# A change to a kernel

A Trainium2 kernel in raw Bass. Each change is traced through the code before it is run; then its result is given, and at the end why.

## The inputs

From the reference program:

~~~python
kernel_name = 'mk_adj_resnorm_d4_adj_r2_e7fe7d'
~~~

The reference program's inputs, by name, type and shape:

~~~text
x: float32 [2048, 256]
adj: float32 [2048, 2048]
L0_gnn_W_sa: float32 [256, 256]
L0_gnn_a_sa: float32 [1, 512]
L0_gnn_W_gcnb: float32 [256, 256]
L0_gnn_b_gcnb: float32 [256]
L0_gnn_Wa: float32 [1, 512]
L0_gnn_ba: float32 [1]
L0_gnn_Wb: float32 [1, 512]
L0_gnn_bb: float32 [1]
L1_gnn_W: float32 [8, 256, 32]
L1_gnn_b: float32 [8, 32]
L2_gnn_W: float32 [256, 256]
L2_gnn_b: float32 [256]
L3_gnn_W: float32 [256, 256]
L3_gnn_b: float32 [256]
~~~

## The kernel

This version passes the check below. Parts that the changes do not touch are left out, as marked.

~~~python
import math
from contextlib import ExitStack
import concourse.bass as bass
from concourse import mybir
F32 = mybir.dt.float32
F16 = mybir.dt.float16
ALU = mybir.AluOpType
ACT = mybir.ActivationFunctionType
P = 128
CI = 512
LN_EPS = 1e-5
DEN_EPS = 1e-5
DEG_EPS = 1e-8
SLOPE = 0.01
E_EXP = 15
W_EXP = 6
HI, LO = 0, 1
PARTS = ((HI, HI), (HI, LO), (LO, HI))
def build(nc, x, adj, W_sa, a_sa, W_gcnb, b_gcnb, Wa, ba, Wb, bb, W1, b1, W2, b2, W3, b3, out):
    N, D = x.shape
    T = N // P
    K = D // P
    C = N // CI
    TC = CI // P
    HALF = T // 2
    RING = 2 * TC
    XS = 2 * TC
    HEADS = W1.shape[0]
    LAYERS = 3
    STEPS = LAYERS * C
    HW = D + 2
    U, ONE, V = D, D + 2, D + 2
    GW = D + 4
    with ExitStack() as ctx:
        def sb(name, shape, dt=F32):
            return ctx.enter_context(nc.sbuf_tensor(name, shape, dt))
        def sem(name):
            return ctx.enter_context(nc.semaphore(name))
        adjT = sb("adjT", [P, C, T, CI], F16)
        rows = sb("rows", [P, TC * N])
        adj_in = rows[:, :].rearrange("p (s n) -> p s n", s=TC)
        xs = rows[:, :].bitcast(F16).rearrange("p (l h t d) -> p l h t d", l=2, h=2, t=T)
        x_in = sb("x_in", [P, XS, D])
        v = x_in[:, TC:XS, :]
        w_raw = v.rearrange("p (l k) n -> p l k n", k=K)
        xT = sb("xT", [P, 2, K, P])
        x32 = sb("x32", [P, T, D])
        hs = sb("hs", [P, 2, T, HW], F16)
        gs = sb("gs", [P, 2, T, GW], F16)
        sl = sb("sl", [P, N])
        YT = sl[:, 0:K * CI].bitcast(F16).rearrange("p (h k n) -> p h k n", h=2, k=K)
        products = sl[:, 0:2 * K * D].rearrange("p (k d) -> p k d", d=D)
        lr = sb("lr", [P, TC, CI])
        er = sb("er", [P, RING, 2, CI], F16)
        adj16 = er[:, 0:TC, :, :].rearrange("p s h n -> p (s h n)").rearrange("p (s n) -> p s n", s=2)
        a_bc = lr[:, 2, :]
        w1_raw = lr[:, 3, :].rearrange("p (k n) -> p k n", k=K)
        wH = sb("wH", [P, K, HW])
        wG = sb("wG", [P, K, GW])
        wL = sb("wL", [P, LAYERS, 2, K, D], F16)
        bias = sb("bias", [P, 1 + LAYERS, D])
        bab = sb("bab", [P, 2])
        ident = sb("ident", [P, P])
        ident16 = sb("ident16", [P, P], F16)
        sl_col = sb("sl_col", [P, TC])
        srs = sb("srs", [P, 2, T])
        row_eps = sb("row_eps", [P, T])
        top = sb("top", [P, 2])
        vab = sb("vab", [P, T, 2])
        scale = sb("scale", [P, LAYERS, T])
        zscale = sb("zscale", [P, LAYERS, T])
        bscale = sb("bscale", [P, LAYERS, T])
        btmp = sb("btmp", [P, D])
        half = sb("half", [P, D])
# ... lines 75 to 80 left out
        ps = ctx.enter_context(nc.psum_tensor("ps", [P, 8, CI], F32))
        X_BANK, S_BANK = 6, 7
        TOP_BANK = X_BANK
        XA = TC
        Z_BANK = 4
        def blocks(part):
            return ps[:, TC + part, :].bitcast(F16).rearrange("p (r n) -> p r n", n=P)
        def h_bank(t):
            return 2 * (t % 2)
        def g_bank(t):
            return h_bank(t) + 1
        def wt(l):
            return ps[:, X_BANK if l == 1 else S_BANK, :].rearrange("p (k n) -> p k n", k=K)
        def y(c, it):
            return x_in[:, bass.ds((c % 2) * TC + it, 1), :]
        def gates(c):
            return ab[:, bass.ds((c % 2) * TC, TC), :]
        x_loaded = [sem(f"x_loaded{i}") for i in range(XS)]
        adj_loaded = [sem(f"adj_loaded{i}") for i in range(TC)]
        sa_weights = sem("sa_weights")
        gcn_weights = sem("gcn_weights")
        bab_loaded = sem("bab_loaded")
        square_weights = sem("square_weights")
        w1_loaded = sem("w1_loaded")
        biases_loaded = sem("biases_loaded")
        ident_ready = sem("ident_ready")
        tables_ready = sem("tables_ready")
# ... lines 108 to 112 left out
        w_transposed = sem("w_transposed")
        w_hi = sem("w_hi")
        w_split = sem("w_split")
        x_transposed = sem("x_transposed")
        xT_copied = sem("xT_copied")
        x_kept = sem("x_kept")
        adj_cast = sem("adj_cast")
        adj_transposed = sem("adj_transposed")
        act_copied = sem("act_copied")
        dve_copied = sem("dve_copied")
        hg_done = sem("hg_done")
        hg_copied = sem("hg_copied")
        hg_split = sem("hg_split")
        sl_done = sem("sl_done")
        sl_copied = sem("sl_copied")
        eps_ready = sem("eps_ready")
# ... lines 129 to 154 left out
        x_t = x.rearrange("(t p) d -> t p d", p=P)
        adj_t = adj.rearrange("(t p) n -> t p n", p=P)
        out_p = out.rearrange("(c t p) d -> c p t d", p=P, t=2)
        def split_step(s, layers=LAYERS):
            layer = s // C
            if not isinstance(layer, int):
                layer = layer.with_bounds(min_val=0, max_val=layers - 1)
            return layer, s % C
        def row(v1):
            return v1.rearrange("(a n) -> a n", a=1)
        DVE_SLOT = 2
        ACT_RELUS = T - T // TC
        def act_relus(jt):
            return jt + 1 - (jt + TC - DVE_SLOT) // TC
        SUM_AT, TANH_AT, NORM_AT, HI_AT, LO_AT = 1, 4, 5, 9, 10
        AGG_AT, GATE_AT, GATED_AT = RING - 1, RING + 2, RING + 3
        GATE_0_AT, GATED_0_AT = 1, 3
        block = ctx.enter_context(nc.Block())
        @block.sync
        def _(sp):
            def load_x(t):
                if t >= XS:
                    sp.wait_ge(x_transposed, t - XS + 1)
                    sp.wait_ge(x_kept, t - XS + 1)
                sp.dma_start(x_in[:, t % XS, :], x_t[t]).then_inc(x_loaded[t % XS], 16)
            def load_adj(c, it, behind=True):
                t = c * TC + it
                if behind:
                    sp.wait_ge(adj_cast, 2 * (t - TC + 1))
                sp.dma_start(adj_in[:, it, :], adj_t[t]).then_inc(adj_loaded[it], 16)
            load_x(0)
            sp.dma_start(a_bc, a_sa.broadcast_to([P, 2 * D])).then_inc(sa_weights, 16)
            sp.dma_start(wG[:, :, 0:D], W_gcnb.rearrange("(k p) e -> p k e", p=P)).then_inc(gcn_weights, 16)
            load_x(1)
            for t in range(T // 2):
                for tx in range(2 * t + 2, min(2 * t + 4, T)):
                    load_x(tx)
                load_adj(t // TC, t % TC, t >= TC)
            with sp.Fori(C // 2, C) as c:
                for it in range(TC):
                    load_adj(c, it)
            sp.wait_ge(x_transposed, T)
            sp.wait_ge(x_kept, T)
            for l, w in ((1, W2), (2, W3)):
                sp.dma_start(w_raw[:, l - 1], w.rearrange("(k p) i -> p k i", p=P)).then_inc(square_weights, 16)
            for t in range(0, T, 2):
                sp.wait_ge(xn_ready, LAYERS * T + t + 2)
                sp.dma_start(out_p[t // 2], x32[:, t:t + 2, :]).then_inc(stored, 16)
            sp.wait_ge(stored, 16 * (T // 2))
        @block.gpsimd
        def _(pool):
            nc.gpsimd.memset(ident[:, :], 0.0).then_inc(ident_ready, 1)
            pool.wait_ge(ident_ready, 1)
            nc.gpsimd.affine_select(out=ident[:, :], in_=ident[:, :], compare_op=ALU.not_equal, fill=1.0,
                                    base=0, pattern=[[-1, P]], channel_multiplier=1).then_inc(ident_ready, 1)
            pool.wait_ge(ident_ready, 2)
            nc.gpsimd.tensor_copy(ident16[:, :], ident[:, :]).then_inc(ident_ready, 1)
            nc.gpsimd.memset(half[:, :], 0.5)
            nc.gpsimd.memset(minus_half[:, :], -0.5)
            nc.gpsimd.memset(hs[:, HI, :, D:D + 1], 1.0)
            nc.gpsimd.memset(gs[:, HI, :, ONE:ONE + 1], 1.0)
            nc.gpsimd.memset(gs[:, HI, :, ONE + 1:GW], 0.0)
            nc.gpsimd.memset(gs[:, LO, :, ONE:GW], 0.0)
            nc.gpsimd.memset(scale[:, 0:2, :], 1.0)
            nc.gpsimd.memset(zscale[:, 0:2, :], 2.0 ** -W_EXP)
            nc.gpsimd.memset(bscale[:, 0:1, :], 1.0)
            nc.gpsimd.memset(bscale[:, 2:3, :], 1.0).then_inc(tables_ready, 1)
            pool.wait_ge(tables_ready, 1)
            with pool.Fori(0, T // XS) as r:
                for i in range(XS):
                    pool.wait_ge(x_loaded[i], 16 * (r + 1))
                    nc.gpsimd.tensor_tensor(x32[:, bass.ds(r * XS + i, 1), :], x_in[:, i:i + 1, :],
                                            half[:, :].rearrange("p (o d) -> p o d", o=1), ALU.add
                                            ).then_inc(x_kept, 1)
            for k in range(K):
                pool.dma_start(w1_raw[:, k, :].rearrange("p (h e) -> p h e", h=HEADS),
                               W1[:, k * P:(k + 1) * P, :].rearrange("h p e -> p h e")).then_inc(w1_loaded, 16)
            for n, b in enumerate((b_gcnb, b1.rearrange("h e -> (h e)"), b2, b3)):
                pool.dma_start(bias[:, n, :], row(b).broadcast_to([P, D])).then_inc(biases_loaded, 16)
            pool.wait_ge(biases_loaded, 16 * (1 + LAYERS))
            pool.sem_inc(bias_added, 1)
            def inverse_root(count, a, b):
                pool.wait_ge(var_ready, count)
                nc.gpsimd.tensor_tensor(rs[:, a:b], rs[:, a:b], minus_half[:, a:b], ALU.pow).then_inc(rs_ready, 1)
            def add_bias(n, l, t):
                pool.wait_ge(split_ready, n + 1)
                pool.wait_ge(bias_added, n + 1)
                nc.gpsimd.tensor_tensor(btmp[:, :], bias[:, bass.ds(l + 1, 1), :],
                                        bscale[:, bass.ds(l, 1), bass.ds(t, 1)].broadcast_to([P, 1, D]),
                                        ALU.mult).then_inc(bias_temp, 1)
                pool.wait_ge(bias_temp, n + 1)
                nc.gpsimd.tensor_tensor(x32[:, bass.ds(t, 1), :], x32[:, bass.ds(t, 1), :], btmp[:, :],
                                        ALU.add).then_inc(bias_added, 1)
            with pool.Fori(0, C - 1) as c:
                inverse_root(c + 1, 0, TC)
                for it in range(TC):
                    add_bias(c * TC + it, 0, c * TC + it)
            pool.wait_ge(xb_read, C)
            nc.gpsimd.tensor_tensor(scale[:, 2, :], scale[:, 2, :], minus_half[:, :], ALU.pow
                                    ).then_inc(dis_ready, 1)
            inverse_root(C, 0, TC)
            for it in range(TC):
                add_bias((C - 1) * TC + it, 0, (C - 1) * TC + it)
            with pool.Fori(0, STEPS - C) as s:
                l, c = split_step(s, LAYERS - 1)
                for pair in range(TC // 2):
                    inverse_root(C + 2 * s + pair + 1, 2 * pair, 2 * pair + 2)
                for it in range(TC):
                    add_bias(T + s * TC + it, l + 1, c * TC + it)
            with pool.Fori(STEPS - C, STEPS) as s:
                for pair in range(TC // 2):
                    inverse_root(C + 2 * s + pair + 1, 2 * pair, 2 * pair + 2)
        @block.scalar
        def _(act):
            act.dma_start(wH[:, :, 0:D], W_sa.rearrange("(k p) e -> p k e", p=P)).then_inc(sa_weights, 16)
            for n, w in enumerate((Wa, Wb)):
                for part in range(2):
                    act.dma_start(wG[:, :, D + 2 * part + n],
                                  w[0, part * D:(part + 1) * D].rearrange("(k p) -> p k", p=P),
                                  allow_slow_non_contiguous=True).then_inc(gcn_weights, 16)
            for n, b in enumerate((ba, bb)):
                act.dma_start(bab[:, n:n + 1], row(b).broadcast_to([P, 1])).then_inc(bab_loaded, 16)
            act.sem_inc(xT_copied, 1)
            act.sem_inc(act_copied, 1)
            act.sem_inc(sl_copied, 1)
            def copy_x(t, i):
                act.wait_ge(x_transposed, t + 1)
                nc.scalar.activation(xT[:, i % 2, :, :], ps[:, X_BANK, 0:D].rearrange("p (k n) -> p k n", k=K),
                                     ACT.Copy).then_inc(xT_copied, 1)
            def take_hi(t, i):
                act.wait_ge(cols_copied, t + 1)
                act.nop(nofuse=True)
                nc.scalar.activation(hs[:, HI, bass.ds(t, 1), 0:D], ps[:, h_bank(i), 0:D], ACT.Copy)
                act.wait_ge(hg_done, 2 * t + 2)
                act.nop(nofuse=True)
                nc.scalar.activation(gs[:, HI, bass.ds(t, 1), 0:U + 2], ps[:, g_bank(i), 0:U + 2],
                                     ACT.Copy).then_inc(hg_copied, 1)
            def spread_s_left(q):
                act.wait_ge(sl_done, q + 2)
                act.nop(nofuse=True)
                nc.scalar.activation(sl[:, bass.ds(q * CI, CI)], ps[:, S_BANK, :], ACT.Copy,
                                     scale=1.0 - SLOPE).then_inc(sl_copied, 1)
            def take_blocks(c, it):
                t = c * TC + it
                act.wait_ge(adj_transposed, 2 * t + 2)
                act.nop(nofuse=True)
                nc.scalar.activation(adjT[:, bass.ds(c, 1), HALF:T, it * P:(it + 1) * P], blocks(1),
                                     ACT.Copy).then_inc(act_copied, 1)
            with act.Fori(0, C // 2) as c:
                copy_x(c * XS, 0)
                for it in range(TC):
                    for i in (2 * it, 2 * it + 1):
                        if i + 1 < XS:
                            copy_x(c * XS + i + 1, i + 1)
                        take_hi(c * XS + i, i)
                    take_blocks(c, it)
                    if i % TC == TC - 1:
                        spread_s_left(2 * c + i // TC)
            with act.Fori(C // 2, C) as c:
                for it in range(TC):
                    take_blocks(c, it)
            def split_weights_hi(l):
                if l == 0:
                    act.wait_ge(w1_loaded, 16 * K)
                else:
                    act.wait_ge(w_transposed, l)
                nc.scalar.activation(wL[:, l, HI, :, :], wt(l) if l else w1_raw, ACT.Copy,
                                     scale=2.0 ** W_EXP).then_inc(w_hi, 1)
            act.wait_ge(adj_transposed, 2 * T)
            def exponentials(c, tail, ahead=True):
                for jt in range(T):
                    n = c * T + jt
                    if jt % TC != DVE_SLOT:
                        if jt == TC - 1 and not tail:
                            act.wait_ge(w_split, 1)
                        act.wait_ge(rest_ready, n + 1)
                        act.nop(nofuse=True)
                        nc.scalar.activation(lr[:, jt % TC, :], sl[:, bass.ds(c * CI, CI)], ACT.Relu,
                                             bias=srs[:, 0, jt:jt + 1]).then_inc(relu_ready, 1)
                        act.wait_ge(relu_ready, c * ACT_RELUS + act_relus(jt))
                    else:
                        act.wait_ge(dve_relu_ready, c * (T - ACT_RELUS) + jt // TC + 1)
                    if jt == 0 and not tail:
                        act.wait_ge(shifted, 1)
                        nc.scalar.activation(row_eps[:, :], row_eps[:, :], ACT.Exp).then_inc(eps_ready, 1)
                    act.wait_ge(e_used, n + 1)
                    nc.scalar.activation(er[:, jt % RING, HI, :], lr[:, jt % TC, :], ACT.Exp,
                                         bias=srs[:, 1, jt:jt + 1], scale=-1.0)
                    nc.scalar.activation(lr[:, jt % TC, :], lr[:, jt % TC, :], ACT.Exp,
                                         bias=srs[:, 1, jt:jt + 1], scale=-1.0).then_inc(exp_done, 1)
                    if jt < LAYERS and not tail:
                        split_weights_hi(jt)
                    if jt == TANH_AT and tail:
                        squash_sum(c - 1)
                    if jt == HI_AT and tail:
                        split_hi_0(c - 1)
                    if jt == GATE_0_AT and not tail:
                        squash_gates(0)
                    if jt == GATE_AT and ahead:
                        squash_gates(c + 1)
            def squash_gates(c):
                act.wait_ge(ab_ready, c + 1)
                act.nop(nofuse=True)
                nc.scalar.activation(gates(c), gates(c), ACT.Tanh, scale=0.5).then_inc(ab_tanh, 1)
            def squash_sum(c):
                for it in range(TC):
                    act.wait_ge(sum_ready, c * TC + it + 2)
                    act.nop(nofuse=True)
                    nc.scalar.activation(y(c, it), y(c, it), ACT.Tanh, scale=0.5).then_inc(sum_tanh, 1)
            def split_hi_0(c):
                for it in range(TC):
                    t = c * TC + it
                    act.wait_ge(xn_ready, t + 1)
                    act.nop(nofuse=True)
                    nc.scalar.activation(xs[:, 0, HI, bass.ds(t, 1), :], x32[:, bass.ds(t, 1), :],
                                         ACT.Copy).then_inc(hi_ready, 1)
            exponentials(0, False)
            with act.Fori(1, C - 1) as c:
                exponentials(c, True)
            exponentials(C - 1, True, False)
            squash_sum(C - 1)
            split_hi_0(C - 1)
            def evacuate(s):
                for k in range(K):
                    act.wait_ge(yt_done, K * s + k + 1)
                    nc.scalar.activation(YT[:, HI, k, :], ps[:, bass.ds((s % 2) * K + k, 1), :],
                                         ACT.Copy).then_inc(yt_hi, 1)
            def split_hi(s):
                l, c = split_step(s, LAYERS - 1)
                for it in range(TC):
                    act.wait_ge(xn_ready, T + s * TC + it + 1)
                    nc.scalar.activation(xs[:, bass.ds((l + 1) % 2, 1), HI, bass.ds(c * TC + it, 1), :],
                                         x32[:, bass.ds(c * TC + it, 1), :], ACT.Copy,
                                         scale=scale[:, bass.ds(l + 1, 1), bass.ds(c * TC + it, 1)]
                                         ).then_inc(hi_ready, 1)
            evacuate(0)
            act.wait_ge(dis_ready, 1)
            with act.Fori(1, STEPS - C + 1) as s:
                split_hi(s - 1)
                evacuate(s)
            with act.Fori(STEPS - C + 1, STEPS) as s:
                evacuate(s)
        @block.vector
        def _(dve):
            done = [0]
            class Chain:
                def __init__(self, turn=0, per=0):
                    self.base, self.per, self.k, self.turn = done[0], per, 0, turn
                def __call__(self, ins):
                    self.k += 1
                    ins.then_inc(dve_done, 1)
                def wait(self, back=0):
                    dve.wait_ge(dve_done, self.turn * self.per + (self.base + self.k - back))
                def end(self, turns=1):
                    assert turns == 1 or self.k == self.per, self.k
                    done[0] = self.base + self.k * turns
            dve.sem_inc(dve_copied, 1)
            dve.sem_inc(hg_split, 2)
            dve.sem_inc(sum_ready, 1)
            dve.sem_inc(rest_ready, TC)
            dve.sem_inc(sl_done, 1)
            dve.wait_ge(sa_weights, 16 * 2)
            chain = Chain()
# ... lines 418 to 424 left out
            def take_cols(t, i):
                h = h_bank(i)
                dve.wait_ge(hg_done, 2 * t + 1)
                nc.vector.tensor_copy(sl_col[:, i % TC:i % TC + 1], ps[:, h, D + 1:D + 2])
                nc.vector.tensor_copy(row_eps[:, bass.ds(t, 1)], ps[:, h, D + 1:D + 2])
                nc.vector.tensor_scalar(srs[:, 0, bass.ds(t, 1)], ps[:, h, D:D + 1], 1.0 - SLOPE, None, ALU.mult)
                nc.vector.tensor_scalar(srs[:, 1, bass.ds(t, 1)], ps[:, h, D:D + 1], -SLOPE, None,
                                        ALU.mult).then_inc(cols_copied, 1)
            def take_lo(t, i):
                h, g = h_bank(i), g_bank(i)
                dve.wait_ge(hg_copied, t + 1)
                nc.vector.tensor_tensor(hs[:, LO, bass.ds(t, 1), 0:D], ps[:, h, 0:D],
                                        hs[:, HI, bass.ds(t, 1), 0:D], ALU.subtract)
                nc.vector.tensor_tensor(vab[:, bass.ds(t, 1), :], ps[:, g, V:V + 2], bab[:, :], ALU.add)
                nc.vector.tensor_tensor(gs[:, LO, bass.ds(t, 1), 0:U + 2], ps[:, g, 0:U + 2],
                                        gs[:, HI, bass.ds(t, 1), 0:U + 2], ALU.subtract).then_inc(hg_split, 1)
            def cast(c, it):
                dve.wait_ge(adj_loaded[it], 16 * (c + 1))
                for part in range(2):
                    nc.vector.tensor_copy(adj16[:, it % 2, part * HALF * P:(part + 1) * HALF * P],
                                          adj_in[:, it, part * HALF * P:(part + 1) * HALF * P]
                                          ).then_inc(adj_cast, 1)
            def take_blocks(c, it):
                dve.wait_ge(adj_transposed, 2 * (c * TC + it) + 1)
                nc.vector.tensor_copy(adjT[:, bass.ds(c, 1), 0:HALF, it * P:(it + 1) * P],
                                      blocks(0)).then_inc(dve_copied, 1)
            with dve.Fori(0, C // 2) as c:
                for it in range(TC):
                    i = 2 * it
                    if i % TC == 0:
                        dve.wait_ge(sl_done, 2 * c + i // TC + 1)
                    take_cols(c * XS + i, i)
                    cast(c, it)
                    take_lo(c * XS + i, i)
                    take_cols(c * XS + i + 1, i + 1)
                    take_lo(c * XS + i + 1, i + 1)
                    take_blocks(c, it)
            dve.wait_ge(cols_copied, T)
            nc.vector.tensor_reduce(top[:, 0:1], srs[:, 1, :], mybir.AxisListType.X, ALU.max).then_inc(top_local, 1)
            dve.wait_ge(top_spread, 1)
            nc.vector.tensor_reduce(top[:, 1:2], ps[:, TOP_BANK, 0:P], mybir.AxisListType.X, ALU.max
                                    ).then_inc(top_local, 1)
            dve.wait_ge(top_local, 2)
            nc.vector.tensor_scalar(srs[:, 1, :], srs[:, 1, :], top[:, 1:2], E_EXP * math.log(2.0), ALU.subtract,
                                    ALU.add)
            nc.vector.tensor_scalar(row_eps[:, :], row_eps[:, :], SLOPE, top[:, 1:2], ALU.mult, ALU.subtract
                                    ).then_inc(shifted, 1)
            with dve.Fori(C // 2, C) as c:
                for it in range(TC):
                    cast(c, it)
                    take_blocks(c, it)
            dve.wait_ge(tables_ready, 1)
            dve.wait_ge(biases_loaded, 16 * (1 + LAYERS))
            dve.wait_ge(x_kept, T)
            dve.wait_ge(sl_copied, C + 1)
            def split_weights_lo(l):
                dve.wait_ge(w_hi, l + 1)
                nc.vector.scalar_tensor_tensor(out=wL[:, l, LO, :, :], in0=wt(l) if l else w1_raw,
                                               scalar=2.0 ** W_EXP, in1=wL[:, l, HI, :, :], op0=ALU.mult,
                                               op1=ALU.subtract).then_inc(w_split, 1)
            def relu(c, jt):
                dve.wait_ge(rest_ready, c * T + jt + 1)
                nc.vector.tensor_scalar(lr[:, jt % TC, :], sl[:, bass.ds(c * CI, CI)], srs[:, 0, jt:jt + 1], 0.0,
                                        ALU.add, ALU.max).then_inc(dve_relu_ready, 1)
            def rest(c, jt):
                dve.wait_ge(exp_done, c * T + jt + 1)
                nc.vector.tensor_tensor(er[:, jt % RING, LO, :], lr[:, jt % TC, :], er[:, jt % RING, HI, :],
                                        ALU.subtract).then_inc(rest_ready, 1)
            def mask(c, jt):
                dve.wait_ge(rest_ready, c * T + jt + TC + 1)
                nc.vector.tensor_tensor(er[:, jt % RING, :, :], er[:, jt % RING, :, :],
                                        adjT[:, bass.ds(c, 1), jt, :].broadcast_to([P, 2, CI]),
                                        ALU.mult).then_inc(e_ready, 1)
            def take_aggregate(c, behind):
                if behind:
                    dve.wait_ge(xn_ready, (c - 1) * TC)
                dve.wait_ge(xb_done, c + 1)
                nc.vector.tensor_tensor(gates(c), ps[:, 0:TC, U:U + 2], vab[:, bass.ds(c * TC, TC), :],
                                        ALU.add).then_inc(ab_ready, 1)
                nc.vector.tensor_copy(bscale[:, 1, bass.ds(c * TC, TC)], ps[:, 0:TC, ONE])
                nc.vector.tensor_scalar(scale[:, 2, bass.ds(c * TC, TC)], ps[:, 0:TC, ONE], DEG_EPS, None,
                                        ALU.add)
                for it in range(TC):
                    ins = nc.vector.tensor_tensor(y(c, it), ps[:, it:it + 1, 0:D], bias[:, 0:1, :], ALU.add)
                ins.then_inc(xb_read, 1)
            def gate(c, chain):
                dve.wait_ge(ab_tanh, c + 1)
                chain(nc.vector.tensor_scalar(gates(c), gates(c), 0.5, 0.5, ALU.mult, ALU.add))
                chain.wait()
                dve.wait_ge(xb_read, c + 1)
                for it in range(TC):
                    ins = nc.vector.tensor_scalar(y(c, it), y(c, it), ab[:, bass.ds((c % 2) * TC + it, 1), 1:2],
                                                  None, ALU.mult)
                chain(ins)
            def add_attention(c, chain):
                dve.wait_ge(eps_ready, 1)
                dve.wait_ge(e_used, (c + 1) * T + RING)
                chain(nc.vector.scalar_tensor_tensor(out=rd[:, :], in0=row_eps[:, bass.ds(c * TC, TC)],
                                                     scalar=DEN_EPS * 2.0 ** E_EXP, in1=ps[:, XA:XA + TC, D],
# ... lines 524 to 533 left out
            def variance_0(c, chain):
# ... lines 535 to 540 left out
                chain.wait()
                dve.nop(nofuse=True)
                for it in range(TC):
                    ins = nc.vector.bn_stats(st[:, it, :], x_in[:, bass.ds((c % 2) * TC + it, 1), :])
                chain(ins)
                chain.wait()
                dve.nop(nofuse=True)
                for it in range(TC):
                    ins = nc.vector.bn_aggr(mv[:, it, :], st[:, it, :])
# ... lines 550 to 552 left out
            def normalise_0(c):
                dve.wait_ge(rs_ready, c + 1)
                for it in range(TC):
                    nc.vector.tensor_scalar(x32[:, bass.ds(c * TC + it, 1), :], y(c, it), mv[:, it, 0:1],
                                            rs[:, it:it + 1], ALU.subtract, ALU.mult).then_inc(xn_ready, 1)
            def split_lo_0(c):
                for it in range(TC):
                    t = c * TC + it
                    dve.wait_ge(hi_ready, t + 1)
                    nc.vector.tensor_tensor(xs[:, 0, LO, bass.ds(t, 1), :], x32[:, bass.ds(t, 1), :],
                                            xs[:, 0, HI, bass.ds(t, 1), :], ALU.subtract).then_inc(split_ready, 1)
            def chunk_0(c, chain, tail, ahead=True):
                for jt in range(T):
                    if (jt + DVE_SLOT) % TC == DVE_SLOT:
                        relu(c, jt + DVE_SLOT)
                    rest(c, jt)
                    if jt < LAYERS and not tail:
                        split_weights_lo(jt)
                    if jt > 0:
                        mask(c, jt - 1)
                    if jt == SUM_AT and tail:
                        add_attention(c - 1, chain)
                    if jt == NORM_AT and tail:
                        variance_0(c - 1, chain)
                    if jt == NORM_AT + 1 and tail:
                        normalise_0(c - 1)
                    if jt == GATED_0_AT and not tail:
                        gate(0, chain)
                    if jt == AGG_AT and ahead:
                        take_aggregate(c + 1, tail)
                    if jt == LO_AT and tail:
                        split_lo_0(c - 1)
                    if jt == GATED_AT and ahead:
                        gate(c + 1, chain)
                mask(c, T - 1)
            take_aggregate(0, False)
            chain = Chain()
            chunk_0(0, chain, False)
            chain.end()
            with dve.Fori(1, C - 1) as c:
                chain = Chain(c - 1, 8)
                chunk_0(c, chain, True)
            chain.end(C - 2)
            chain = Chain()
            chunk_0(C - 1, chain, True, False)
            dve.wait_ge(dis_ready, 1)
            chain(nc.vector.tensor_scalar(zscale[:, 2, :], scale[:, 2, :], 2.0 ** -W_EXP, None, ALU.mult))
# ... lines 600 to 604 left out
            def split_yt(s):
                for k in range(K):
                    dve.wait_ge(yt_hi, K * s + k + 1)
                    nc.vector.tensor_tensor(YT[:, LO, k, :], ps[:, bass.ds((s % 2) * K + k, 1), :],
                                            YT[:, HI, k, :], ALU.subtract).then_inc(yt_split, 1)
            def norm(s, chain, last):
                l, c = split_step(s, LAYERS if last else LAYERS - 1)
                pairs = [(0, 1), (2, 3)]
                dve.wait_ge(xn_ready, T + s * TC)
# ... lines 614 to 657 left out
        def _(pe):
            pe.sem_inc(e_used, RING)
            pe.wait_ge(ident_ready, 3)
            def transpose_x(t, i):
                pe.wait_ge(xT_copied, t + 1)
                for k in range(K):
                    ins = pe.transpose(ps[:, X_BANK, k * P:(k + 1) * P], x_in[:, i, k * P:(k + 1) * P],
                                       ident[:, :])
                ins.then_inc(x_transposed, 1)
            def h_and_G(t, i):
                pe.wait_ge(xT_copied, t + 2)
                pe.wait_ge(hg_split, t + 1)
                for bank, w, width in ((h_bank(i), wH, HW), (g_bank(i), wG, GW)):
                    for k in range(K):
                        ins = pe.matmul(ps[:, bank, 0:width], xT[:, i % 2, k, :], w[:, k, :], start=(k == 0),
                                        stop=(k == K - 1))
                    ins.then_inc(hg_done, 1)
            def spread_s_left(q):
                pe.wait_ge(cols_copied, (q + 1) * TC)
                pe.wait_ge(sl_copied, q + 1)
                for i in range(TC):
                    ins = pe.matmul(ps[:, S_BANK, i * P:(i + 1) * P], sl_col[:, i:i + 1].broadcast_to([P, P]),
                                    ident[:, :], start=True, stop=True)
                ins.then_inc(sl_done, 1)
            def transpose_adj(c, it):
                t = c * TC + it
                for part in range(2):
                    pe.wait_ge(adj_cast, 2 * t + part + 1)
                    pe.wait_ge(act_copied if part else dve_copied, t + 1)
                    for jt in range(part * HALF, (part + 1) * HALF):
                        ins = pe.transpose(blocks(part)[:, jt % HALF, :], adj16[:, it % 2, jt * P:(jt + 1) * P],
                                           ident16[:, :])
                    ins.then_inc(adj_transposed, 1)
            pe.wait_ge(folded, 2 * K)
            pe.wait_ge(gcn_weights, 16 * 5)
            with pe.Fori(0, C // 2) as c:
                pe.wait_ge(x_loaded[0], 16 * (c + 1))
                transpose_x(c * XS, 0)
# ... lines 696 to 704 left out
            def transpose_weights(l):
                for ki in range(K):
                    for ko in range(K):
                        ins = pe.transpose(wt(l)[:, ki, ko * P:(ko + 1) * P],
                                           w_raw[:, l - 1, ko, ki * P:(ki + 1) * P], ident[:, :])
                ins.then_inc(w_transposed, 1)
            def aggregate_G(c, tiles):
                for jt in tiles:
                    for it in range(TC):
                        for part, width in ((HI, ONE + 1), (LO, U + 2)):
                            ins = pe.matmul(ps[:, it, 0:width], adjT[:, bass.ds(c, 1), jt, it * P:(it + 1) * P],
                                            gs[:, part, jt, 0:width], start=(jt == 0 and part == HI),
                                            stop=(jt == T - 1 and part == LO))
                return ins
            def attend(c):
                for jt in range(T):
                    pe.wait_ge(e_ready, c * T + jt + 1)
                    for it in range(TC):
                        for n, (e_part, h_part) in enumerate(PARTS):
                            width = D + 1 if h_part == HI else D
                            ins = pe.matmul(ps[:, XA + it, 0:width], er[:, jt % RING, e_part, it * P:(it + 1) * P],
                                            hs[:, h_part, jt, 0:width], start=(jt == 0 and n == 0),
                                            stop=(jt == T - 1 and n == len(PARTS) - 1))
                    ins.then_inc(e_used, 1)
            pe.wait_ge(xT_copied, T + 1)
            pe.wait_ge(top_local, 1)
            pe.matmul(ps[:, TOP_BANK, 0:P], top[:, 0:1].broadcast_to([P, P]), ident[:, :], start=True,
                      stop=True).then_inc(top_spread, 1)
            pe.wait_ge(hg_split, T + 2)
            pe.wait_ge(tables_ready, 1)
# ... lines 735 to 737 left out
            ins.then_inc(xb_done, 1)
            pe.wait_ge(square_weights, 16 * (LAYERS - 1))
            pe.wait_ge(shifted, 1)
            pe.wait_ge(sl_copied, C + 1)
            for l in range(1, LAYERS):
                transpose_weights(l)
            with pe.Fori(0, C - 1) as c:
                pe.wait_ge(act_copied, T + 1)
                pe.wait_ge(dve_copied, T + 1)
                pe.wait_ge(xb_read, c + 1)
                aggregate_G(c + 1, range(T)).then_inc(xb_done, 1)
                pe.wait_ge(sum_ready, c * TC + 1)
                pe.wait_ge(w_split, LAYERS)
                attend(c)
            pe.wait_ge(sum_ready, (C - 1) * TC + 1)
            attend(C - 1)
            def aggregate(s, k, tiles):
                l, c = split_step(s)
                for jt in tiles:
                    for part in (HI, LO):
                        ins = pe.matmul(ps[:, bass.ds((s % 2) * K + k, 1), :],
                                        xs[:, bass.ds(l % 2, 1), part, jt, k * P:(k + 1) * P],
                                        adjT[:, bass.ds(c, 1), jt, :],
                                        start=(jt == 0 and part == HI), stop=(jt == T - 1 and part == LO))
                return ins
            def project(s):
                pe.wait_ge(yt_split, K * (s + 1))
                pe.wait_ge(var_ready, C + 2 * s)
                for it in range(TC):
                    for k in range(K):
                        for n, (y_part, w_part) in enumerate(PARTS):
                            ins = pe.matmul(ps[:, Z_BANK + it, 0:D], YT[:, y_part, k, it * P:(it + 1) * P],
                                            wL[:, bass.ds(split_step(s)[0], 1), w_part, k, :],
                                            start=(k == 0 and n == 0), stop=(k == K - 1 and n == len(PARTS) - 1))
                    ins.then_inc(z_done, 1)
            START, FIRST, REST = range(TC + 2), range(T - TC), range(T - TC, T)
            def step(s, project_last):
                pe.wait_ge(split_ready, split_step(s)[0] * T + (T - TC))
                aggregate(s, 0, START)
                if project_last:
                    project(s - 1)
                aggregate(s, 0, FIRST[len(START):])
                aggregate(s, 1, FIRST)
                pe.wait_ge(split_ready, split_step(s)[0] * T + T)
                for k in range(K):
                    aggregate(s, k, REST).then_inc(yt_done, 1)
# ... lines 784 to 796 left out
_INS = ['x', 'adj', 'L0_gnn_W_sa', 'L0_gnn_a_sa', 'L0_gnn_W_gcnb', 'L0_gnn_b_gcnb', 'L0_gnn_Wa', 'L0_gnn_ba',
        'L0_gnn_Wb', 'L0_gnn_bb', 'L1_gnn_W', 'L1_gnn_b', 'L2_gnn_W', 'L2_gnn_b', 'L3_gnn_W', 'L3_gnn_b']
def kernel(**inputs):
# ... lines 800 to 805 left out
    for name in _INS:
        a = _np.ascontiguousarray(inputs[name])
        arrays[f"in_{name}_dram"] = a
        args.append(nc.dram_tensor(f"in_{name}_dram", a.shape, _mybir.dt.from_np(a.dtype), kind="ExternalInput").ap())
    shape = inputs['x'].shape
    args.append(nc.dram_tensor("out_0_dram", shape, _mybir.dt.float32, kind="ExternalOutput").ap())
# ... lines 812 to 815 left out
~~~

## The check

Each version is built for the chip and then run in the instruction-level simulator with its race detector on. The run must end, and the outputs must be finite and agree with the reference within bounds. A version can fail by a data race, a semaphore race, a deadlock, NaN or inf, wrong values, a read of memory that it has not written, or a refusal by the build. The simulator fills memory that was never written with NaN and refuses most reads of bytes that still belong to an earlier tile.

## Change 1, to the kernel above

~~~diff
--- before.py
+++ after.py
@@ -38,7 +38,7 @@
             return ctx.enter_context(nc.semaphore(name))
         adjT = sb("adjT", [P, C, T, CI], F16)
         rows = sb("rows", [P, TC * N])
-        adj_in = rows[:, :].rearrange("p (s n) -> p s n", s=TC)
+        adj16 = rows[:, :].bitcast(F16)[:, 0:TC * N].rearrange("p (s n) -> p s n", s=TC)
         xs = rows[:, :].bitcast(F16).rearrange("p (l h t d) -> p l h t d", l=2, h=2, t=T)
         x_in = sb("x_in", [P, XS, D])
         v = x_in[:, TC:XS, :]
@@ -52,7 +52,6 @@
         products = sl[:, 0:2 * K * D].rearrange("p (k d) -> p k d", d=D)
         lr = sb("lr", [P, TC, CI])
         er = sb("er", [P, RING, 2, CI], F16)
-        adj16 = er[:, 0:TC, :, :].rearrange("p s h n -> p (s h n)").rearrange("p (s n) -> p s n", s=2)
         a_bc = lr[:, 2, :]
         w1_raw = lr[:, 3, :].rearrange("p (k n) -> p k n", k=K)
         wH = sb("wH", [P, K, HW])
@@ -116,10 +115,8 @@
         x_transposed = sem("x_transposed")
         xT_copied = sem("xT_copied")
         x_kept = sem("x_kept")
-        adj_cast = sem("adj_cast")
         adj_transposed = sem("adj_transposed")
-        act_copied = sem("act_copied")
-        dve_copied = sem("dve_copied")
+        blocks_copied = [sem(f"blocks_copied{i}") for i in range(2)]
         hg_done = sem("hg_done")
         hg_copied = sem("hg_copied")
         hg_split = sem("hg_split")
@@ -168,7 +165,7 @@
             return jt + 1 - (jt + TC - DVE_SLOT) // TC
         SUM_AT, TANH_AT, NORM_AT, HI_AT, LO_AT = 1, 4, 5, 9, 10
         AGG_AT, GATE_AT, GATED_AT = RING - 1, RING + 2, RING + 3
-        GATE_0_AT, GATED_0_AT = 1, 3
+        W1_AT, GATED_0_AT = 0, RING
         block = ctx.enter_context(nc.Block())
         @block.sync
         def _(sp):
@@ -177,22 +174,12 @@
                     sp.wait_ge(x_transposed, t - XS + 1)
                     sp.wait_ge(x_kept, t - XS + 1)
                 sp.dma_start(x_in[:, t % XS, :], x_t[t]).then_inc(x_loaded[t % XS], 16)
-            def load_adj(c, it, behind=True):
-                t = c * TC + it
-                if behind:
-                    sp.wait_ge(adj_cast, 2 * (t - TC + 1))
-                sp.dma_start(adj_in[:, it, :], adj_t[t]).then_inc(adj_loaded[it], 16)
             load_x(0)
             sp.dma_start(a_bc, a_sa.broadcast_to([P, 2 * D])).then_inc(sa_weights, 16)
             sp.dma_start(wG[:, :, 0:D], W_gcnb.rearrange("(k p) e -> p k e", p=P)).then_inc(gcn_weights, 16)
             load_x(1)
-            for t in range(T // 2):
-                for tx in range(2 * t + 2, min(2 * t + 4, T)):
-                    load_x(tx)
-                load_adj(t // TC, t % TC, t >= TC)
-            with sp.Fori(C // 2, C) as c:
-                for it in range(TC):
-                    load_adj(c, it)
+            for t in range(2, T):
+                load_x(t)
             sp.wait_ge(x_transposed, T)
             sp.wait_ge(x_kept, T)
             for l, w in ((1, W2), (2, W3)):
@@ -203,12 +190,19 @@
             sp.wait_ge(stored, 16 * (T // 2))
         @block.gpsimd
         def _(pool):
+            def load_adj(c, it, behind=True):
+                t = c * TC + it
+                if behind:
+                    pool.wait_ge(adj_transposed, 2 * (t - TC + 1))
+                pool.dma_start(adj16[:, it, :], adj_t[t]).then_inc(adj_loaded[it], 16)
             nc.gpsimd.memset(ident[:, :], 0.0).then_inc(ident_ready, 1)
             pool.wait_ge(ident_ready, 1)
             nc.gpsimd.affine_select(out=ident[:, :], in_=ident[:, :], compare_op=ALU.not_equal, fill=1.0,
                                     base=0, pattern=[[-1, P]], channel_multiplier=1).then_inc(ident_ready, 1)
             pool.wait_ge(ident_ready, 2)
             nc.gpsimd.tensor_copy(ident16[:, :], ident[:, :]).then_inc(ident_ready, 1)
+            for it in range(TC):
+                load_adj(0, it, False)
             nc.gpsimd.memset(half[:, :], 0.5)
             nc.gpsimd.memset(minus_half[:, :], -0.5)
             nc.gpsimd.memset(hs[:, HI, :, D:D + 1], 1.0)
@@ -226,11 +220,15 @@
                     nc.gpsimd.tensor_tensor(x32[:, bass.ds(r * XS + i, 1), :], x_in[:, i:i + 1, :],
                                             half[:, :].rearrange("p (o d) -> p o d", o=1), ALU.add
                                             ).then_inc(x_kept, 1)
+                    if i % 2 == 1:
+                        load_adj(r + 1, i // 2)
             for k in range(K):
                 pool.dma_start(w1_raw[:, k, :].rearrange("p (h e) -> p h e", h=HEADS),
                                W1[:, k * P:(k + 1) * P, :].rearrange("h p e -> p h e")).then_inc(w1_loaded, 16)
             for n, b in enumerate((b_gcnb, b1.rearrange("h e -> (h e)"), b2, b3)):
                 pool.dma_start(bias[:, n, :], row(b).broadcast_to([P, D])).then_inc(biases_loaded, 16)
+            for it in range(TC):
+                load_adj(C - 1, it)
             pool.wait_ge(biases_loaded, 16 * (1 + LAYERS))
             pool.sem_inc(bias_added, 1)
             def inverse_root(count, a, b):
@@ -275,7 +273,7 @@
             for n, b in enumerate((ba, bb)):
                 act.dma_start(bab[:, n:n + 1], row(b).broadcast_to([P, 1])).then_inc(bab_loaded, 16)
             act.sem_inc(xT_copied, 1)
-            act.sem_inc(act_copied, 1)
+            act.sem_inc(blocks_copied[1], 1)
             act.sem_inc(sl_copied, 1)
             def copy_x(t, i):
                 act.wait_ge(x_transposed, t + 1)
@@ -299,7 +297,7 @@
                 act.wait_ge(adj_transposed, 2 * t + 2)
                 act.nop(nofuse=True)
                 nc.scalar.activation(adjT[:, bass.ds(c, 1), HALF:T, it * P:(it + 1) * P], blocks(1),
-                                     ACT.Copy).then_inc(act_copied, 1)
+                                     ACT.Copy).then_inc(blocks_copied[1], 1)
             with act.Fori(0, C // 2) as c:
                 copy_x(c * XS, 0)
                 for it in range(TC):
@@ -310,9 +308,6 @@
                     take_blocks(c, it)
                     if i % TC == TC - 1:
                         spread_s_left(2 * c + i // TC)
-            with act.Fori(C // 2, C) as c:
-                for it in range(TC):
-                    take_blocks(c, it)
             def split_weights_hi(l):
                 if l == 0:
                     act.wait_ge(w1_loaded, 16 * K)
@@ -320,7 +315,6 @@
                     act.wait_ge(w_transposed, l)
                 nc.scalar.activation(wL[:, l, HI, :, :], wt(l) if l else w1_raw, ACT.Copy,
                                      scale=2.0 ** W_EXP).then_inc(w_hi, 1)
-            act.wait_ge(adj_transposed, 2 * T)
             def exponentials(c, tail, ahead=True):
                 for jt in range(T):
                     n = c * T + jt
@@ -342,14 +336,16 @@
                                          bias=srs[:, 1, jt:jt + 1], scale=-1.0)
                     nc.scalar.activation(lr[:, jt % TC, :], lr[:, jt % TC, :], ACT.Exp,
                                          bias=srs[:, 1, jt:jt + 1], scale=-1.0).then_inc(exp_done, 1)
-                    if jt < LAYERS and not tail:
-                        split_weights_hi(jt)
+                    if jt == W1_AT and not tail:
+                        split_weights_hi(0)
+                    if jt == RING - 1 and not tail:
+                        squash_gates(0)
+                        for l in range(1, LAYERS):
+                            split_weights_hi(l)
                     if jt == TANH_AT and tail:
                         squash_sum(c - 1)
                     if jt == HI_AT and tail:
                         split_hi_0(c - 1)
-                    if jt == GATE_0_AT and not tail:
-                        squash_gates(0)
                     if jt == GATE_AT and ahead:
                         squash_gates(c + 1)
             def squash_gates(c):
@@ -408,7 +404,7 @@
                 def end(self, turns=1):
                     assert turns == 1 or self.k == self.per, self.k
                     done[0] = self.base + self.k * turns
-            dve.sem_inc(dve_copied, 1)
+            dve.sem_inc(blocks_copied[0], 1)
             dve.sem_inc(hg_split, 2)
             dve.sem_inc(sum_ready, 1)
             dve.sem_inc(rest_ready, TC)
@@ -438,23 +434,16 @@
                 nc.vector.tensor_tensor(vab[:, bass.ds(t, 1), :], ps[:, g, V:V + 2], bab[:, :], ALU.add)
                 nc.vector.tensor_tensor(gs[:, LO, bass.ds(t, 1), 0:U + 2], ps[:, g, 0:U + 2],
                                         gs[:, HI, bass.ds(t, 1), 0:U + 2], ALU.subtract).then_inc(hg_split, 1)
-            def cast(c, it):
-                dve.wait_ge(adj_loaded[it], 16 * (c + 1))
-                for part in range(2):
-                    nc.vector.tensor_copy(adj16[:, it % 2, part * HALF * P:(part + 1) * HALF * P],
-                                          adj_in[:, it, part * HALF * P:(part + 1) * HALF * P]
-                                          ).then_inc(adj_cast, 1)
-            def take_blocks(c, it):
-                dve.wait_ge(adj_transposed, 2 * (c * TC + it) + 1)
-                nc.vector.tensor_copy(adjT[:, bass.ds(c, 1), 0:HALF, it * P:(it + 1) * P],
-                                      blocks(0)).then_inc(dve_copied, 1)
+            def take_blocks(c, it, part=0):
+                dve.wait_ge(adj_transposed, 2 * (c * TC + it) + part + 1)
+                nc.vector.tensor_copy(adjT[:, bass.ds(c, 1), part * HALF:(part + 1) * HALF, it * P:(it + 1) * P],
+                                      blocks(part)).then_inc(blocks_copied[part], 1)
             with dve.Fori(0, C // 2) as c:
                 for it in range(TC):
                     i = 2 * it
                     if i % TC == 0:
                         dve.wait_ge(sl_done, 2 * c + i // TC + 1)
                     take_cols(c * XS + i, i)
-                    cast(c, it)
                     take_lo(c * XS + i, i)
                     take_cols(c * XS + i + 1, i + 1)
                     take_lo(c * XS + i + 1, i + 1)
@@ -469,12 +458,7 @@
                                     ALU.add)
             nc.vector.tensor_scalar(row_eps[:, :], row_eps[:, :], SLOPE, top[:, 1:2], ALU.mult, ALU.subtract
                                     ).then_inc(shifted, 1)
-            with dve.Fori(C // 2, C) as c:
-                for it in range(TC):
-                    cast(c, it)
-                    take_blocks(c, it)
             dve.wait_ge(tables_ready, 1)
-            dve.wait_ge(biases_loaded, 16 * (1 + LAYERS))
             dve.wait_ge(x_kept, T)
             dve.wait_ge(sl_copied, C + 1)
             def split_weights_lo(l):
@@ -563,11 +547,14 @@
                                             xs[:, 0, HI, bass.ds(t, 1), :], ALU.subtract).then_inc(split_ready, 1)
             def chunk_0(c, chain, tail, ahead=True):
                 for jt in range(T):
+                    if jt < T // 2 and not tail:
+                        for part in range(2):
+                            take_blocks((T // 2 + jt) // TC, jt % TC, part)
                     if (jt + DVE_SLOT) % TC == DVE_SLOT:
                         relu(c, jt + DVE_SLOT)
                     rest(c, jt)
-                    if jt < LAYERS and not tail:
-                        split_weights_lo(jt)
+                    if jt == W1_AT and not tail:
+                        split_weights_lo(0)
                     if jt > 0:
                         mask(c, jt - 1)
                     if jt == SUM_AT and tail:
@@ -578,14 +565,18 @@
                         normalise_0(c - 1)
                     if jt == GATED_0_AT and not tail:
                         gate(0, chain)
-                    if jt == AGG_AT and ahead:
+                    if jt == RING - 1 and not tail:
+                        dve.wait_ge(biases_loaded, 16 * (1 + LAYERS))
+                        take_aggregate(0, False)
+                        for l in range(1, LAYERS):
+                            split_weights_lo(l)
+                    if jt == (AGG_AT if tail else RING + 1) and ahead:
                         take_aggregate(c + 1, tail)
                     if jt == LO_AT and tail:
                         split_lo_0(c - 1)
                     if jt == GATED_AT and ahead:
                         gate(c + 1, chain)
                 mask(c, T - 1)
-            take_aggregate(0, False)
             chain = Chain()
             chunk_0(0, chain, False)
             chain.end()
@@ -681,11 +672,11 @@
                 ins.then_inc(sl_done, 1)
             def transpose_adj(c, it):
                 t = c * TC + it
+                pe.wait_ge(adj_loaded[it], 16 * (c + 1))
                 for part in range(2):
-                    pe.wait_ge(adj_cast, 2 * t + part + 1)
-                    pe.wait_ge(act_copied if part else dve_copied, t + 1)
+                    pe.wait_ge(blocks_copied[part], t + 1)
                     for jt in range(part * HALF, (part + 1) * HALF):
-                        ins = pe.transpose(blocks(part)[:, jt % HALF, :], adj16[:, it % 2, jt * P:(jt + 1) * P],
+                        ins = pe.transpose(blocks(part)[:, jt % HALF, :], adj16[:, it, jt * P:(jt + 1) * P],
                                            ident16[:, :])
                     ins.then_inc(adj_transposed, 1)
             pe.wait_ge(folded, 2 * K)
@@ -742,8 +733,8 @@
             for l in range(1, LAYERS):
                 transpose_weights(l)
             with pe.Fori(0, C - 1) as c:
-                pe.wait_ge(act_copied, T + 1)
-                pe.wait_ge(dve_copied, T + 1)
+                for part in range(2):
+                    pe.wait_ge(blocks_copied[part], T + 1)
                 pe.wait_ge(xb_read, c + 1)
                 aggregate_G(c + 1, range(T)).then_inc(xb_done, 1)
                 pe.wait_ge(sum_ready, c * TC + 1)
~~~

### Trace

1. The diff, hunk by hunk.
- `adj16` becomes an f16 view of the first `TC * N` halves of `rows`; `adj_in` goes, and so does the alias on `er`.
- `adj_cast`, `act_copied` and `dve_copied` go; `blocks_copied[0..1]` come.
- `W1_AT`, `GATED_0_AT` = 0, `RING` replace two constants.
- SP keeps only the x loads; pool gets `load_adj`, with DRAM f32 to SBUF f16: tiles 0–3 early, 4–11 in the `r` loop, 12–15 after the bias DMAs.
- ACT loses its second-half block copies and `act.wait_ge(adj_transposed, 2 * T)`; weight splits 1 and 2 and `squash_gates(0)` move to jt = RING-1.
- DVE loses `cast`; `take_blocks` gains `part`; second-half copies move into `chunk_0(0)`; `take_aggregate(0)`, the bias wait and the splits move to jt = 7; `take_aggregate(1)` moves to jt = 9.
- PE waits on `adj_loaded` and `blocks_copied`.

2. Sizes. `xs` and `rows` agree only if 4·T·D = 8N, so D = 256, K = 2. `blocks` holds 8 f16 blocks of 128 in a 2 KiB bank; HALF = 8 fits, so T = 16, C = 4, N = 2048, TC = 4, RING = XS = 8. `adj16` is 8192 halves, 16 KiB, exactly `xs[:, 0]`. No SBUF tensor grows.

3. Is the casting DMA legal? It is `pool.dma_start(adj16[:, it, :], adj_t[t])`. The Trainium skill's DMA page ties a cast during DMA to GpSimd issue, and this is GpSimd. The destination is [128, 2048] with a static `it`; the source index (r+1)*4+it reaches at most 11 of 16. Legal.

4. Who writes `adj16` before PE reads it, and may a reload overwrite a tile in use? PE waits `adj_loaded[it] >= 16 * (c + 1)`. A reload of t waits `adj_transposed >= 2 * (t - TC + 1)`: for t = 4 that is 2, both parts of tile 0; for t = 15 it is 24, both parts of tile 11. PE increments after each part's last transpose, and it had itself waited for the previous load, so only one DMA is in flight per `adj_loaded` semaphore. The full count rule of the skill is kept.

5. Does pool block the x stream? At r = 0, i = 1 it has done `x_kept` = 2 and waits for `adj_transposed` 2. That needs x tiles 0–2, all within the first eight loads. At r = 0, i = 7 it waits for 8, tile 3, needing x up to 7. At r = 1, i = 1 it waits for 10, tile 4; x 8–10 need `x_kept` 1–3, already 10 by then. At r = 1, i = 7 it waits for 16, tile 7, whose load (1,3) was issued in r = 0. No cycle.

6. Tiles 12–15: pool waits 18, 20, 22, 24, met only when PE transposes tiles 8–11, which needs DVE copies in `chunk_0(0)`. DVE up to jt = 7 needs `w1_loaded` (through ACT) and `biases_loaded`; both sets of DMAs are issued before these waits. `bias_added` comes later and is not needed here. This closes on program order in pool.

7. PE's second-half transposes lie around lines 735–737, left out and untouched by the diff. The printed increment `ins.then_inc(xb_done, 1)` follows them. `blocks_copied[0]` runs 1 + 8 + 8 = 17, and `[1]` runs 1 + 8 (ACT) + 8 (DVE) = 17, matching `T + 1`.

8. Can ACT and DVE increments of `blocks_copied[1]` be confused? DVE's first, for tile 8 part 1, waits `adj_transposed` 18. PE reaches 18 only after `blocks_copied[1] >= 9`, which is ACT's one plus all eight copies. The two producers are therefore ordered through PE. Not a semaphore race.

9. Ring start. Eight credits let ACT run jt = 0..7. At jt = 8 ACT needs `e_used` 9, hence PE `attend(0)` tile 0, hence `w_split` 3, `xb_read` 1 and `xb_done` 2. DVE at jt = 7: copies tile 15, `rest(7)`, `mask(6)`, waits biases, `take_aggregate(0)` on `xb_done` 1, then `split_weights_lo(1)` and `(2)`. ACT at jt = 7: `squash_gates(0)` on `ab_ready` 1, then the hi splits on `w_transposed`. PE transposes weights after `xb_done` 1 and without waiting for `xb_read`. Each wait is met without a jt = 8 event. A cycle would need PE to want `rest(8)` first, and it does not.

10. Onward: DVE jt = 8 runs `gate(0)`, with `ab_tanh` 1 given by ACT at 7. At jt = 9 `take_aggregate(1)` needs `xb_done` 2, issued before `attend(0)`. ACT at jt = 10 needs `ab_ready` 2, then DVE at 11 gates. `w_split` 1, wanted by ACT at jt = 3, comes from DVE at jt = 0.

11. The removed ACT wait: what did it protect? Mainly `er`, aliased by the old `adj16`; that alias is gone. `sl[0:CI]`, written by `spread_s_left(0)`, is read by ACT at jt = 0, where `rest_ready` is pre-filled. ACT's later wait on `sl_done` 3 follows PE's `sl_copied >= 2`, so that write is known complete. `srs[:, 1]` is guarded by `shifted`.

12. Does `mask(0, jt)` on DVE see `adjT[0]`? It now runs before `take_aggregate(0)`, which used to come first. The part 0 copies finished before PE's tile 8 (`blocks_copied[0] >= 9`), and DVE waits `adj_transposed` 17 at jt = 0. Part 1, ACT's, is covered by `adj_transposed` 18. Chunks 2 and 3 are covered by PE's wait for 17 and `xb_done` 2.

13. Banks. Transposes use 4 and 5, `aggregate_G` 0–3, weight transposes 6 and 7, `attend` 4–7. `attend` follows `blocks_copied` 17 and `w_split` 3. ACT reads bank 7 while DVE reads bank 6, each DVE read behind `w_hi`. PE rewrites bank 5 only after the part 1 copy. No bank collision.

14. Other reuse. `y(1)` is `x_in[4:8]`, aliased by `w_raw`; `take_aggregate(1)` waits `xb_done` 2, after the weight transposes on PE. `xs[:, 0]` over `adj16` is first written in chunk 1 after `xn_ready`, which follows every DVE block copy and so every transpose. `add_attention` and `variance_0` are partly left out; their printed waits are unchanged. Chain counts do not move.

15. The riskiest new access is the early `mask` on `adjT[0]` together with the shared `blocks_copied[1]`; both are closed by `dve.wait_ge(adj_transposed, 2 * (c * TC + it) + part + 1)` and PE's `blocks_copied[part]` wait. No fault was found, and the forecast is a pass, with some doubt left for the unprinted PE lines.

Verdict before the run: it passes the check (chance of passing: 80 in 100).

### Result

The version passed the check.

## Why change 1 passed

A near version deadlocked:

~~~text
DeadlockException: Deadlock detected!
simulate(): machine quiescent with 41 timeline(s) still parked — deadlock:
  core 0 I-2114: parked on SemWait { wait: SyncWait { sync_type: semaphore, id: 117, ant_name: Some("biases_loaded"), wait_mode: sem_ge_imm, wait_value: Some(64), wait_reg: None }, receive_overhead_ns: 11 }
  core 0 I-271: parked on SemWait { wait: SyncWait { sync_type: semaphore, id: 131, ant_name: Some("adj_transposed"), wait_mode: sem_ge_imm, wait_value: Some(20), wait_reg: None }, receive_overhead_ns: 8 }
[cut]
~~~

From that version to this one:

~~~diff
--- before.py
+++ after.py
@@ -223,6 +223,4 @@
                     if i % 2 == 1:
                         load_adj(r + 1, i // 2)
-            for it in range(TC):
-                load_adj(C - 1, it)
             for k in range(K):
                 pool.dma_start(w1_raw[:, k, :].rearrange("p (h e) -> p h e", h=HEADS),
@@ -230,4 +228,6 @@
             for n, b in enumerate((b_gcnb, b1.rearrange("h e -> (h e)"), b2, b3)):
                 pool.dma_start(bias[:, n, :], row(b).broadcast_to([P, D])).then_inc(biases_loaded, 16)
+            for it in range(TC):
+                load_adj(C - 1, it)
             pool.wait_ge(biases_loaded, 16 * (1 + LAYERS))
             pool.sem_inc(bias_added, 1)
@@ -460,5 +460,4 @@
                                     ).then_inc(shifted, 1)
             dve.wait_ge(tables_ready, 1)
-            dve.wait_ge(biases_loaded, 16 * (1 + LAYERS))
             dve.wait_ge(x_kept, T)
             dve.wait_ge(sl_copied, C + 1)
@@ -568,4 +567,5 @@
                         gate(0, chain)
                     if jt == RING - 1 and not tail:
+                        dve.wait_ge(biases_loaded, 16 * (1 + LAYERS))
                         take_aggregate(0, False)
                         for l in range(1, LAYERS):
~~~

The easiest place to break is pool's instruction order. The last four reloads, `load_adj(C - 1, it)`, wait for `adj_transposed` 18, 20, 22 and 24. Tile 8 can be transposed on first-half credits alone, because `blocks_copied` is already 1 + 8 = 9. Tile 9 needs 10, and that credit comes only from DVE's `take_blocks` inside `chunk_0(0)`.

In the near version the reloads stood ahead of the W1 and bias DMAs, while DVE stood at `dve.wait_ge(biases_loaded, 16 * (1 + LAYERS))` before `chunk_0(0)`. Pool waited for tile 9, tile 9 for DVE, and DVE for bias DMAs queued behind pool's wait. The message prints both ends: `biases_loaded` at 64 and `adj_transposed` at 20. It names no engines; by the code these are likely DVE and pool.

Here the W1 and bias DMAs are issued before those waits, and DVE's bias wait stands at jt = 7, after the copies of tiles 8 to 15. Pool's order is the essential part: with the reloads first, `split_weights_lo(0)` at jt = 0 would still need `w1_loaded`, through ACT's `w_hi`, while pool waited for 22 (not run).

The deciding rule is from the code: a DMA queued behind a wait cannot help to satisfy that wait.

On a chip. No chip run of this version is shown, and a pass in the simulator leaves that open.

The trace in hindsight. The forecast was right. Step 6 decided it: it saw that both DMA groups are issued ahead of the waits and closed on pool's program order, which is the order the near version had reversed.

One part of step 6 is false: "pool waits 18, 20, 22, 24, met only when PE transposes tiles 8–11, which needs DVE copies in `chunk_0(0)`". 18 needs no such copy, since tile 8 asks for `blocks_copied` 9 and the first half gives 9; 20 is the first that does, as the message shows.

Step 1's "SP keeps only the x loads" is too narrow: SP also keeps the `a_sa`, `W_gcnb`, `W2` and `W3` loads and the output stores. The verdict does not rest on it.

Steps 5 and 7 rested partly on left-out PE lines. The pass settles those doubts for the simulator.

To carry over. When a change puts waiting loads into an engine's queue, list the DMAs queued behind each wait and check that the engine which must satisfy it needs none of them first.
